# Patch embedding, recurrent layer and top-two routed sixteen-expert feed-forward, 65 tokens

A Trainium2 kernel in raw Bass, and a series of changes to it. Each change is traced through the code, then its result is given.

Each engine walks one common slot number `n`: `step(n)` carries the patch projection, normalisation, recurrence, routing and row sends of 65 tokens, and `step_b` carries 80 expert tiles of 256 rows from slot `AHEAD` - 3 onward. The vector engine picks two experts per token in groups given by `SIZES`, adds the tensor engine's ranks to a running `count`, and turns the counts into an early and a late tile plan. The pool engine scatters normalised rows to `sent` and expert outputs to `back`. The sync engine loads tiles, brings `back` in by chunks of tokens and stores finished chunks, after the vector engine has added them to `h1` with softmax gates. Explicit semaphores, counted per token, group, tile or chunk, order the queues.

## The inputs

The reference program's inputs, by name, type and shape:

~~~text
x: float32 [128, 3, 224, 224]
L0_tok_W: float32 [128, 2352]
L0_tok_b: float32 [128]
L0_tok_class_token: float32 [1, 128]
L0_tok_pos_embed: float32 [65, 128]
L0_attn_W_ih: float32 [512, 128]
L0_attn_W_hh: float32 [512, 128]
L0_attn_b_ih: float32 [512]
L0_attn_b_hh: float32 [512]
L0_ffn_router_w: float32 [16, 128]
L0_ffn_router_b: float32 [16]
L0_ffn_w1: float32 [16, 512, 128]
L0_ffn_b1: float32 [16, 512]
L0_ffn_w2: float32 [16, 128, 512]
L0_ffn_b2: float32 [16, 128]
~~~

## The kernel

This version passes the check below. Parts that the changes do not touch are left out, as marked.

~~~python
from contextlib import ExitStack
import numpy as np
import concourse.bass as bass
from concourse import mybir
P = 128
B, C, IMG, GRID, HID = 128, 3, 224, 8, 128
PATCH = IMG // GRID
IN_D = C * PATCH * PATCH
T = GRID * GRID + 1
KC = IN_D // P
KREST = IN_D - KC * P
KBIAS = 64
KS = 8
E, FF = 16, 512
FC = FF // P
TOKENS = T * B
HALVES = 2
ROWS = HALVES * P
CAP = TOKENS + ROWS
TILES_B = (2 * TOKENS - E) // ROWS + E
ROW = HID + 2
EPS = 1e-5
W_SCALE = 1024.0
G_SCALE = 256.0
E_SCALE = 256.0
PIECE = 256
PIECES = E * 2 * FF // PIECE
TWICE = 16
NE = 7
UG = 8
SIZES = [8] * 6 + [6, 4, 4, 3]
EARLY_GROUPS = 6
THIN = 4
THREE = 3
EARLY = 32
SINGLE_IN, SINGLE_DOWN = 16, 5
AHEAD = 64
assert EARLY <= -(-(2 * P * sum(SIZES[:EARLY_GROUPS]) - E * (ROWS - 1)) // ROWS)
NX = 4
NPOS = 4
NP = 24
NO_ROW = float(1 << 20)
CHUNK = 6
EARLIER, BETWEEN, AHEAD_OF_END = 5, 6, 3
FIRST_SPAN, SECOND_SPAN = 32, 54
CHUNKS = [(t, min(CHUNK, T - t)) for t in range(0, BETWEEN * CHUNK, CHUNK)]
CHUNKS += [(t, min(CHUNK, T - t)) for t in range(BETWEEN * CHUNK, T, CHUNK)]
NB = 4
FIRST_IN = EARLY + E
SECOND_IN = (2 * P * SECOND_SPAN - E) // ROWS + E
BACK_AT = (52, 57, 62, 67, 71, 74)
assert EARLIER * CHUNK <= FIRST_SPAN and (BETWEEN + AHEAD_OF_END) * CHUNK <= SECOND_SPAN
assert (2 * P * FIRST_SPAN - E) // ROWS + E <= FIRST_IN
NO = 12
C_ID, C_TRI, C_ONE, C_IOTA, C_EBASE, C_TOK, C_BSC, C_POW, C_J = np.cumsum([0, P, P, P, UG * E, E, T, 4, 1]).tolist()
C_END = C_J + 1
def constants():
# ... lines 58 to 61 left out
    c[:, C_IOTA:C_EBASE] = np.tile(np.arange(E) - E, UG)
    c[:, C_EBASE:C_TOK] = np.arange(E) * CAP
    c[:, C_TOK:C_BSC] = 2 * (T * np.arange(P)[:, None] + np.arange(T))
    c[:, C_POW] = -0.5
    c[:, C_BSC:C_POW] = [0.5, 0.5, 1.0, 0.5]
    c[:, C_J] = ROWS * np.arange(P)
    return c
def tower(nc, x, w, w_rest, cls, pos, w_ih, w_hh, b_ih, b_hh, rw, rb, we, b1, b2, const, out):
    F32, F16, I32 = mybir.dt.float32, mybir.dt.float16, mybir.dt.int32
    ALU, ACT, AX = mybir.AluOpType, mybir.ActivationFunctionType, mybir.AxisListType
    ctx = ExitStack()
    with ctx:
        def sb(name, shape, dt=F32):
            return ctx.enter_context(nc.sbuf_tensor(name, shape, dt))
        def sem(name):
            return ctx.enter_context(nc.semaphore(name))
        sent = nc.dram_tensor("sent", [E * CAP + ROWS, ROW], F32, kind="Internal").ap()
        back = nc.dram_tensor("back", [2 * TOKENS, HID], F32, kind="Internal").ap()
# ... lines 80 to 86 left out
        def piece_of_field(words):
            spent[0] += words
            return field[:, spent[0] - words:spent[0]]
        def chunks_of_field():
            return piece_of_field(KS * P // 2).bitcast(F16).rearrange("p (a b) -> p a b", a=KS)
# ... lines 92 to 123 left out
        GATE_AT = (1, 0, 4, 2)
# ... lines 125 to 166 left out
        def part(words):
            used[0] += words
            return arena[:, used[0] - words:used[0]]
# ... lines 170 to 176 left out
        pair = [ctx.enter_context(nc.psum_tensor(f"pair{i}", [P, 1024], F32)) for i in range(4)]
# ... lines 178 to 182 left out
        def ps_hT(t):
            return ps_h[:, 0:P] if t < T - 1 else ps_T[:, 0:P]
        def ps_logits(a, b):
            return ps_logit[:, a * E:b * E]
        def alternates(j, single):
            return j >= single and j % 2 == 1
        def previous(j, single):
            return max([i for i in range(j) if alternates(i, single) == alternates(j, single)], default=None)
        def ps_in(j):
            return bank[6 if alternates(j, SINGLE_IN) else 0][:, 0:ROWS]
        def ps_down(j):
            return bank[4 if alternates(j, SINGLE_DOWN) else 1][:, 0:HALVES * HID]
        def ps_up(n, half):
            return bank[(3, 7, 2, 5)[2 * (n % 2) + half]]
        def ps_ranks(g, a, b):
            return (ps_rank[:, a * E:b * E] if ready(g) <= AHEAD else ps_logit[:, (UG + a) * E:(UG + b) * E])
# ... lines 199 to 216 left out
        h_ps, h1_done = sem("h_ps"), sem("h1_done")
        yn_done = sem("yn_done")
        yT_ps, yT_done = sem("yT_ps"), sem("yT_done")
        logit_ps = sem("logit_ps")
        r_logits, r_dve, r_rank = sem("r_logits"), sem("r_dve"), sem("r_rank")
        ids_done = sem("ids_done")
        sent_done = [sem(f"sent_done{i}") for i in range(NP)]
        ex_in = [sem(f"ex_in{i}") for i in range(NE)]
        ex_hi_done, ex_lo_done = sem("ex_hi_done"), sem("ex_lo_done")
# ... lines 226 to 241 left out
        N_FIRST, N_WEIGHTS, N_CONST = 2, 4, 3
        R_MASK, R = 12, 16
        GROUPS = len(SIZES)
        STARTS = np.cumsum([0] + SIZES).tolist()
        def slots(step, tile, steps_first=False):
            for n in range(-5, AHEAD + TILES_B + 4):
                if n <= AHEAD or steps_first:
                    step(n)
                if n >= AHEAD - 3:
                    tile(n - AHEAD)
                if n > AHEAD and not steps_first:
                    step(n)
        def tiles_planned(eng, j):
            if j == 0:
                eng.wait_ge(early_done, 2)
            if j == EARLY:
                eng.wait_ge(late_done, 2)
        def place(t):
            g = max(i for i in range(GROUPS) if STARTS[i] <= t)
            return g, t - STARTS[g]
        def quick(g):
            return SIZES[g] < UG
        def slot_of(t, usual, *late):
            return t + usual if t < T - len(late) else late[t - T + len(late)]
        def shifts(t):
            return slot_of(t, 1, AHEAD + 2)
        def transposes_y(t):
            return slot_of(t, 2, AHEAD + 2, AHEAD + 3)
        def logits_at(t):
            return slot_of(t, 2, AHEAD + 3, AHEAD + 4)
        def starting(g):
            return logits_at(STARTS[g + 1] - 1) + 1
        def pieces_at(g):
            return starting(g) + (1 if starting(g) >= AHEAD else 0)
        def slots_taken(g):
            return 2 if quick(g) else 6 if g < THIN else 4
        def ready(g):
            return pieces_at(g) + slots_taken(g)
        def routed(g):
            return ready(g) + (1 if g < THIN else 0)
        def token_at(slots, n):
            return next((t for t in range(max(n - 5, 0), min(n, T - 1) + 1) if slots(t) == n), -1)
        def send_slots():
            slots, n, room = {}, 0, 0
            for t in range(T):
                for choice in range(2):
                    first = routed(place(t)[0]) + 1
                    if first > n or room == 0:
                        n = max(first, n + 1)
                        room = 2 if n < PIECES - TWICE else 3 if n < AHEAD else 4
                    slots.setdefault(n, []).append((t, choice))
                    room -= 1
            return slots
        PLAN_A, PLAN_B = ready(EARLY_GROUPS - 1), ready(GROUPS - 1)
        assert PLAN_A + 7 <= AHEAD - 3 and PLAN_B + 8 <= AHEAD + EARLY - 3
        def pieces_of(n):
            first = 2 * n if n < TWICE else n + TWICE
            return [p for p in range(first, first + (2 if n < TWICE else 1)) if 0 <= p <= PIECES - 1]
        def through(eng, s, t):
            eng.wait_ge(s, (t + 1))
        SOFTMAX = ((0, FIRST_SPAN, ready(3) + 4), (FIRST_SPAN, SECOND_SPAN, ready(6) + 2))
        LOADS = {**{at: m for m, at in enumerate(BACK_AT)}, 76: 6, 78: 7, 80: 8}
        STORES = {at + 9: m for m, at in enumerate(BACK_AT)}
        SINGLY, TWO = ((0,), (1,), (2,), (3,), (4, 5)), ((0, 1), (2, 3), (4, 5))
        SCALED = {at + 2 + k: (m, i) for m, at in enumerate(BACK_AT) for k, i in enumerate(SINGLY if m < 3 else TWO)}
        ADDED = {at + 4 + k: (m, i) for m, at in enumerate(BACK_AT) for k, i in enumerate(TWO)}
        SUMMED = {at + 7 + k: (m, k) for m, at in enumerate(BACK_AT) for k in range(2)}
        def tiles_landed(eng, tiles):
            for q in range(NO):
                eng.wait_ge(y_out[q], 16 * HALVES * len(range(q, tiles, NO)))
        def norms(n):
            there = [k for k, t in ((0, n + 2), (1, n - 1)) if 0 <= t <= T - 1]
            return slice(there[0], there[-1] + 1) if there else None
        def normed(n):
            return (n + 3)
        def rows_of(region, row):
            return region[bass.ds(row, ROWS), :].rearrange("(p a) w -> p a w", a=HALVES)
        def rows_sent(eng, t):
            eng.wait_ge(sent_done[t % NP], (t // NP + 1) * 32)
        def patches_in(eng, t):
            eng.wait_ge(x_in[(t - 1) % NX], ((t - 1) // NX + 1) * 32)
        block = ctx.enter_context(nc.Block())
        @block.sync
        def _(sp):
            at_row, at_expert, at_pad = (sp.alloc_register(name) for name in ("at_row", "at_expert", "at_pad"))
            def load_patches(t):
                q = (t - 1) % NX
                row = (t - 1) * IN_D
                here = x[bass.ds(row, KC * P), :].rearrange("(p c) b -> p c b", c=KC)
                if t <= 2:
                    sp.dma_start(xraw[q][:, KS:KC, :], here[:, KS:KC, :]).then_inc(x_in[q], 16)
                else:
                    sp.dma_start(xraw[q][:, 0:KC, :], here).then_inc(x_in[q], 16)
                sp.dma_start(xraw[q][0:KREST, KC, :], x[bass.ds(row + KC * P, KREST), :]
                             ).then_inc(x_in[q], 16)
                if t <= 2:
# ... lines 338 to 342 left out
            def step(n):
# ... lines 344 to 352 left out
                if 0 <= t <= T - 1:
                    if t >= NPOS:
                        through(sp, h0_done, t - NPOS)
                    sp.dma_start(posr[:, t % NPOS, :],
                                 pos[bass.ds(t, 1), :].rearrange("a h -> (a h)").partition_broadcast(P)
                                 ).then_inc(pos_in[t % NPOS], 16)
                if n == -4:
# ... lines 360 to 365 left out
                for piece in pieces_of(n + 2):
                    if piece >= NE:
                        through(sp, ex_lo_done, piece - NE)
                    sp.dma_start(ex_raw[:, piece % NE, :], we[:, bass.ds(piece * PIECE, PIECE)]
                                 ).then_inc(ex_in[piece % NE], 16)
                if n == 10:
                    sp.wait_ge(setup_dve, 2)
                    sp.dma_start(rows_of(sent, E * CAP), pad[:, :, :]).then_inc(pads, 16)
                e = n - PLAN_B - 4
                if 0 <= e <= E - 1:
                    if e == 0:
                        sp.wait_ge(pad_rows, 1)
                    sp.reg_load(at_pad, padi[0:1, e:e + 1])
                    row = sp.snap(at_pad, min_val=0, max_val=E * CAP - ROWS)
                    sp.dma_start(rows_of(sent, row), pad[:, :, :]).then_inc(pads, 16)
            def load_back(m):
                t, size = CHUNKS[m]
                if m >= NB:
                    through(sp, add_b, m - NB)
                sp.dma_start(bk[m % NB][:, 0:2 * size, :], back.rearrange("(b r) h -> b r h", r=2 * T)
                             [:, 2 * t:2 * (t + size), :]).then_inc(bk_in[m % NB], 16)
            def store_out(m):
                t, size = CHUNKS[m]
                through(sp, add_b, m)
                sp.dma_start(out[:, t:t + size, :], h1[:, t:t + size, :]).then_inc(out_done, 16)
            def step_b(n):
                j = n + 3
                if 0 <= j <= TILES_B - 1:
                    if j == 0:
                        sp.wait_ge(tok_done, (T - 1 - 3))
                        sp.wait_ge(lo_done, (T - 1 - 3))
                        for t in range(STARTS[EARLY_GROUPS] - NP, STARTS[EARLY_GROUPS]):
                            rows_sent(sp, t)
                    if j == EARLY:
                        for t in range(T - NP, T):
                            rows_sent(sp, t)
                        sp.wait_ge(pads, 16 * (E + 1))
# ... lines 403 to 406 left out
                    sp.reg_load(at_row, tabi[0:1, 1, j:j + 1])
                    row = sp.snap(at_row, min_val=0, max_val=E * CAP)
                    sp.dma_start(xt[j % 4], rows_of(sent, row)).then_inc(xt_in[j % 4], 16)
                j = n + 1
                if 0 <= j <= TILES_B - 1:
                    if j == 0:
                        sp.wait_ge(tok_done, (T - 1))
                        sp.wait_ge(lo_done, (T - 1))
                    if j >= 4:
                        through(sp, y_done, j - 4)
                    sp.reg_load(at_expert, tabi[0:1, 0, j:j + 1])
                    e = sp.snap(at_expert, min_val=0, max_val=E - 1)
                    sp.dma_start(b2r[:, j % 4, :],
                                 b2[bass.ds(e, 1), :].rearrange("a h -> (a h)").partition_broadcast(P)
                                 ).then_inc(b2_in[j % 4], 16)
                if n in STORES:
                    store_out(STORES[n])
                if n in LOADS:
                    if LOADS[n] == 0:
                        sp.wait_ge(ex_lo_done, PIECES)
                        through(sp, h0_done, T - 1)
                        tiles_landed(sp, FIRST_IN)
                    if LOADS[n] == EARLIER:
                        tiles_landed(sp, SECOND_IN)
                    load_back(LOADS[n])
            slots(step, step_b)
            tiles_landed(sp, TILES_B)
            for m in range(BETWEEN + AHEAD_OF_END, len(CHUNKS)):
                load_back(m)
            for m in range(BETWEEN, len(CHUNKS)):
                store_out(m)
            sp.wait_ge(out_done, 16 * len(CHUNKS))
        @block.scalar
        def _(act):
            expert_of = act.alloc_register("expert_of")
            act.dma_start(ws[:, 0:KC - KS, :], w[:, KS:KC, :]).then_inc(w_in, 16)
            act.dma_start(ws[0:KBIAS + 1, KC - KS, :], w_rest).then_inc(w_in, 16)
            act.dma_start(ws_raw, w[:, 0:KS, :]).then_inc(ws_in, 16)
            act.wait_ge(setup_dve, 1)
            act.activation(tc[:, 0:1], c2[:, 0:1], ACT.Tanh)
            act.wait_ge(w_in, 32)
            act.activation(ws[:, 0:KC - KS, :], ws[:, 0:KC - KS, :], ACT.Copy, scale=W_SCALE)
            act.activation(ws[0:KBIAS + 1, KC - KS, :], ws[0:KBIAS + 1, KC - KS, :], ACT.Copy,
                           scale=W_SCALE).then_inc(setup_act, 1)
            act.wait_ge(ws_in, 16)
            act.activation(whi[:, :, :], ws_raw, ACT.Copy, scale=W_SCALE).then_inc(setup_act, 1)
            def split(t, a, b):
                q, r = (t - 1) % NX, (t - 1) % 2
                return act.activation(xhi[r][:, a:b, :], xraw[q][:, a:b, :], ACT.Copy)
            def recurrent_weights():
                act.wait_ge(first_in, 16 * N_FIRST)
                act.wait_ge(weights_in, 16 * N_WEIGHTS)
                act.activation(wih_hi[:, :, :], wih, ACT.Copy, scale=G_SCALE)
                act.activation(whh_hi[:, :, :], whh, ACT.Copy, scale=0.5 * G_SCALE)
                act.activation(tri16[:, :], cst[:, C_TRI:C_ONE], ACT.Copy)
                act.activation(ones16[:, :], cst[:, C_ONE:C_IOTA], ACT.Copy).then_inc(setup_act, 1)
            def step(n):
# ... lines 464 to 473 left out
                if t >= 0:
                    through(act, yT_ps, t)
                    if t >= 2:
                        through(act, logit_ps, t - 2)
# ... lines 478 to 497 left out
                if t >= 0:
                    through(act, shift_done, t)
                    if t >= NP:
                        rows_sent(act, t - NP)
                    act.activation(pay[:, t % NP, 0:HID], h1[:, t, :], ACT.Identity, bias=shift2[:, t % 2:t % 2 + 1],
                                   scale=rstd[:, 1:2]).then_inc(yn_done, 1)
                t = n + 2
                if 0 <= t <= T - 1:
# ... lines 506 to 509 left out
                for p in pieces_of(n):
                    act.wait_ge(ex_in[p % NE], (p // NE + 1) * 16)
                    flat_hi = ex_hi[:, :, :, :].rearrange("p e m f -> p (e m f)")
                    piece = ex_raw[:, p % NE, :]
                    act.activation(flat_hi[:, bass.ds(p * PIECE, PIECE)], piece, ACT.Copy, scale=E_SCALE)
                    act.activation(piece, piece, ACT.Copy, scale=E_SCALE).then_inc(ex_hi_done, 1)
                for k, (t0, t1, at) in enumerate(SOFTMAX):
                    if n == at + 1:
                        exponents(k, t0, t1)
            def exponents(k, t0, t1):
                act.wait_ge(under, 2 * (k + 1))
                act.activation(lg[:, t0:t1, :], lg[:, t0:t1, :], ACT.Exp)
                act.activation(top[:, 1, t0:t1], top[:, 1, t0:t1], ACT.Exp).then_inc(exp_done, 1)
            def scale_second(m, which):
                t, size = CHUNKS[m]
                act.wait_ge(bk_in[m % NB], 16 * (m // NB + 1))
                for i in which:
                    last = act.activation(bk[m % NB][:, 2 * i + 1, :], bk[m % NB][:, 2 * i + 1, :], ACT.Identity,
                                          scale=gates[:, 1, t + i:t + i + 1])
                if which[-1] == size - 1:
                    last.then_inc(scaled_second, 1)
            def gelu(n, half, e):
                act.wait_ge(up_ps, 2 * n + half + 1)
                up = ps_up(n, half)
                for i in range(2):
                    cols = slice(i * ROWS, (i + 1) * ROWS)
                    last = act.activation(up[:, cols], up[:, cols], ACT.Gelu,
                                          bias=b1s[:, bass.ds(e * FC + 2 * half + i, 1)], scale=1.0 / E_SCALE)
                last.then_inc(gelu_done, 1)
            def round_off(n):
                act.wait_ge(gelu_done, 2 * n + 2)
                if n >= 4:
                    through(act, down_ps, n - 4)
                act.activation(hhi[n % 4], pair[n % 2][:, :], ACT.Copy).then_inc(hhi_done, 1)
# ... lines 544 to 563 left out
        def _(dve):
# ... lines 565 to 577 left out
            def constants_in():
                dve.memset(sums[:, :, :], 0.0)
                dve.memset(clipped[:, :], 0.0)
                dve.memset(bases[:, 2 * E:], float(E * CAP)).then_inc(tabs_clear, 1)
                dve.wait_ge(first_in, 16 * N_FIRST)
                dve.wait_ge(weights_in, 16 * N_WEIGHTS)
# ... lines 584 to 598 left out
            def step(n):
                t = n + 1
                if 0 <= t <= T - 1:
                    through(dve, xT_hi_done, t)
                    dve.tensor_tensor(xT_lo[:, t % 2, :], ps_T[:, 0:P], xT_hi[:, t % 2, :],
                                      ALU.subtract).then_inc(xT_lo_done, 1)
                for g in range(GROUPS):
                    if starting(g) == n:
                        route_logits(g, STARTS[g], SIZES[g])
                t0, t1 = n + 2, n - 1
                pre, post = 0 <= t0 <= T - 1, 0 <= t1 <= T - 1
# ... lines 610 to 637 left out
                if both:
                    ins.then_inc(moments, 1)
                    dve.wait_ge(moments, normed(n))
                    dve.tensor_scalar(veps[:, both], mv[:, both, 1], EPS, None, ALU.add).then_inc(veps_done, 1)
                if 0 <= n <= T - 1:
                    through(dve, gates_done, n)
# ... lines 644 to 648 left out
                def shift_of(t):
                    dve.wait_ge(rstd_done, normed(t + 1))
                    dve.scalar_tensor_tensor(shift2[:, t % 2:t % 2 + 1], mv[:, 1, 0:1], -1.0, rstd[:, 1:2], ALU.mult,
                                             ALU.mult).then_inc(shift_done, 1)
# ... lines 653 to 664 left out
                    dve.scalar_tensor_tensor(h2[:, n % 2, :], gate[:, 2, :], 1.0, tc[:, :], ALU.add,
                                             ALU.mult).then_inc(h_done, 1)
                    through(dve, h_hi_done, n)
                    through(dve, h_done, n)
                    dve.tensor_tensor(h2_lo[:, n % 2, :], h2[:, n % 2, :], h2_hi[:, n % 2, :],
                                      ALU.subtract).then_inc(h_lo_done, 1)
                    rest_of_choice(n)
                t = token_at(shifts, n)
                if t + 2 > T - 2:
                    shift_of(t)
                t = n + 4
                if 1 <= t <= T - 1:
                    q, r = (t - 1) % NX, (t - 1) % 2
                    dve.wait_ge(hi_done, t)
                    dve.tensor_tensor(xlo[r][:, :, :], xraw[q][:, 0:KS, :], xhi[r][:, :, :],
                                      ALU.subtract).then_inc(lo_done, 1)
                if n == -2:
                    constants_in()
                if n > T - 1:
                    routing(n)
                    rest_of_choice(n)
                if n == PLAN_B:
                    dve.wait_ge(r_dve, R * GROUPS)
                    dve.tensor_copy(padi[:, :], count[0:1, :]).then_inc(pad_rows, 1)
                for span, g in enumerate((3, 6)):
                    if n == ready(g) + 1:
                        dve.wait_ge(r_dve, g * R + R_MASK + 2)
                        whole_tiles(plan_a, span)
                for late in (False, True):
                    k = n - (PLAN_B if late else PLAN_A)
                    if 0 <= k <= (6 if late else 8):
                        plan_piece(k, late)
                for k, (t0, t1, at) in enumerate(SOFTMAX):
                    if n == at:
                        below_most(t0, t1)
            class Group:
                def __init__(self, g, t0, m, count):
                    self.g, self.m, self.count = g, m, count
                    self.L = lg[:, t0:t0 + m, :]
                    self.D, self.K, self.L2, self.iota = (
                        a[:, 0:m, :] for a in (below, cand, rest, cst[:, C_IOTA:C_EBASE].rearrange(
                            "p (t e) -> p t e", e=E)))
                    self.OH = [oh[:, k, 0:m, :] for k in range(2)]
                    self.most = [top[:, k, t0:t0 + m] for k in range(2)]
                    self.which = (tag[:, t0:t0 + m, 1], second[:, 0:m])
                def by(self, ins):
                    ins.then_inc(r_dve, 1)
                    self.count += 1
                def seen(self):
                    dve.wait_ge(r_dve, self.g * R + self.count)
                def wide(self, row):
                    return row.unsqueeze(2).to_broadcast([P, self.m, E])
                def find(self, k, q):
                    def most():
                        self.by(dve.tensor_reduce(self.most[k], q, AX.X, ALU.max))
                    def less():
                        self.by(dve.tensor_tensor(self.D, q, self.wide(self.most[k]), ALU.subtract))
                    def candidates():
                        self.by(dve.scalar_tensor_tensor(lines(self.K), lines(self.D), 0.0, lines(self.iota),
                                                         ALU.is_ge, ALU.mult))
                    def first():
                        self.by(dve.tensor_reduce(self.which[k], self.K, AX.X, ALU.min))
                    def mask():
                        self.by(dve.tensor_tensor(self.OH[k], self.iota, self.wide(self.which[k]), ALU.is_equal))
                    return most, less, candidates, first, mask
                def without_first(self):
                    self.by(dve.scalar_tensor_tensor(lines(self.L2), lines(self.OH[0]), -1e30, lines(self.L),
                                                     ALU.mult, ALU.add))
                def both(self):
                    self.by(dve.tensor_tensor(mask16[:, 0:self.m, :], self.OH[0], self.OH[1], ALU.add))
                def choose(self, a, b):
                    steps = (*self.find(0, self.L), self.without_first, *self.find(1, self.L2), self.both)
                    assert len(steps) == R_MASK
                    for step in steps[a:b]:
                        if self.g >= 1 or self.count >= 1:
                            self.seen()
                        step()
            def lines(a):
                return a.rearrange("p t e -> p (t e)")
            def route_logits(g, t0, m):
                dve.wait_ge(logit_ps, (t0 + m))
                if g == 0:
                    dve.wait_ge(const_in, 16 * N_CONST)
                dve.tensor_tensor(lg[:, t0:t0 + m, :], ps_logits(0, m).rearrange("p (t e) -> p t e", e=E),
                                  rbs[:, 0:m, :], ALU.add).then_inc(r_logits, 1)
            def route_choice(g, t0, m, a, b):
                through(dve, r_logits, g)
                Group(g, t0, m, a).choose(a, b)
            def route_ranks(g, t0, m):
                r = Group(g, t0, m, R_MASK)
                dve.wait_ge(r_rank, (g + 1))
                r.by(dve.tensor_tensor(rank[:, 0:m, :], ps_ranks(g, 0, m).rearrange("p (t e) -> p t e", e=E),
                                       count[:, :].unsqueeze(1).to_broadcast([P, m, E]), ALU.add))
                r.seen()
                r.by(dve.tensor_tensor(count[:, :], count[:, :], ps_ranks(g, m, m + 1), ALU.add))
            def route_slots(g, t0, m):
                r = Group(g, t0, m, R_MASK + 2)
                r.seen()
                r.by(dve.tensor_tensor(own[:, :, 0:m, :], rank[:, 0:m, :].unsqueeze(1).to_broadcast([P, 2, m, E]),
                                       oh[:, :, 0:m, :], ALU.mult))
                r.seen()
                if g >= 1:
                    dve.wait_ge(ids_done, g)
                r.by(dve.tensor_reduce(slotf[:, :, 0:m], own[:, :, 0:m, :], AX.X, ALU.add))
                assert r.count == R
            def rest_of_choice(n):
                for g in range(GROUPS):
                    k, steps = n - pieces_at(g), R_MASK // slots_taken(g)
                    if 0 <= k < slots_taken(g) and steps > THREE:
                        route_choice(g, STARTS[g], SIZES[g], k * steps + THREE, (k + 1) * steps)
            def routing(n):
                for g in range(GROUPS):
                    if ready(g) == n:
                        route_ranks(g, STARTS[g], SIZES[g])
                    if routed(g) == n:
                        route_slots(g, STARTS[g], SIZES[g])
                for g in range(GROUPS):
                    k, steps = n - pieces_at(g), R_MASK // slots_taken(g)
                    if 0 <= k < slots_taken(g):
                        route_choice(g, STARTS[g], SIZES[g], k * steps, k * steps + min(steps, THREE))
            done = {False: 0, True: 0}
            LEFT = 2 * E
            ENDS = (1, 0)
            SHIFT = ROWS.bit_length() - 1
            expert, offset, first_row, second_half, third_half = (tab1[:, k:k + 1] for k in range(5))
            def by(late, ins):
                ins.then_inc(plan_b if late else plan_a, 1)
                done[late] += 1
            def seen(late):
                dve.wait_ge(plan_b if late else plan_a, done[late])
            def tiles_of(row, late, more, less):
                by(late, dve.scalar_tensor_tensor(whole[:, 0, :], count[:, :], float(more), less, ALU.add,
                                                  ALU.subtract))
                seen(late)
                by(late, dve.tensor_scalar(whole[:, 1, :], whole[:, 0, :], SHIFT, SHIFT, ALU.logical_shift_right,
                                           ALU.logical_shift_left))
                seen(late)
                by(late, dve.tensor_copy(row, whole[:, 1, :]))
                seen(late)
            def whole_tiles(s, span):
                tiles_of(ceiled[:, span, :], False, ROWS - 1, cst[:, C_EBASE:C_TOK])
            def plan_piece(k, late):
# ... lines 807 to 814 left out
                def prefix(rounds):
                    for i in rounds:
                        there, here = sums[:, i % 2], sums[:, (i + 1) % 2]
                        by(late, dve.tensor_tensor(here[:, LEFT:LEFT + entries], there[:, LEFT:LEFT + entries],
                                                   there[:, LEFT - 2 ** i:LEFT + entries - 2 ** i], ALU.add))
                        seen(late)
                if k == 0:
                    if late:
                        tiles_of(lengths[:, 2 * E:], late, ROWS - 1, base[2])
                    else:
                        dve.wait_ge(r_dve, R * EARLY_GROUPS)
                        dve.wait_ge(tabs_clear, 1)
                        tiles_of(taken[:, 0:E], late, 0, cst[:, C_EBASE:C_TOK])
# ... lines 828 to 891 left out
            def remainder(n):
                through(dve, hhi_done, n)
                dve.tensor_tensor(hlo[n % 4], pair[n % 2][:, :], hhi[n % 4], ALU.subtract).then_inc(hlo_done, 1)
            def step_b(n):
# ... lines 896 to 926 left out
                if n == TILES_B // 2:
                    below_most(SECOND_SPAN, T)
                if 0 <= n - TILES_B // 2 - 2 <= 2:
                    gates_of(0, n - TILES_B // 2 - 2, 0, SECOND_SPAN)
                if n in ADDED:
                    if ADDED[n][1][0] == 0:
# ... lines 933 to 937 left out
            def below_most(t0, t1):
                dve.tensor_tensor(lg[:, t0:t1, :], lg[:, t0:t1, :],
                                  top[:, 0, t0:t1].unsqueeze(2).to_broadcast([P, t1 - t0, E]),
                                  ALU.subtract).then_inc(under, 1)
                dve.tensor_tensor(top[:, 1, t0:t1], top[:, 1, t0:t1], top[:, 0, t0:t1], ALU.subtract
                                  ).then_inc(under, 1)
            def gates_of(span, k, t0, t1):
                if k == 0:
                    dve.wait_ge(exp_done, 2 + span)
                    dve.tensor_reduce(total[:, t0:t1], lg[:, t0:t1, :], AX.X, ALU.add).then_inc(gate_done, 1)
                if k == 1:
                    dve.wait_ge(gate_done, 3 * span + 1)
                    dve.reciprocal(gates[:, 0, t0:t1], total[:, t0:t1]).then_inc(gate_done, 1)
                if k == 2:
                    dve.wait_ge(gate_done, 3 * span + 2)
                    dve.tensor_tensor(gates[:, 1, t0:t1], top[:, 1, t0:t1], gates[:, 0, t0:t1], ALU.mult
                                      ).then_inc(gate_done, 1)
            def add_first(m, which):
                t, size = CHUNKS[m]
                dve.wait_ge(bk_in[m % NB], 16 * (m // NB + 1))
                for i in which:
                    ins = dve.scalar_tensor_tensor(h1[:, t + i, :], bk[m % NB][:, 2 * i, :],
                                                   gates[:, 0, t + i:t + i + 1], h1[:, t + i, :], ALU.mult, ALU.add)
                if which[-1] == size - 1:
                    ins.then_inc(add_a, 1)
            def add_second(m, a, b):
                t, size = CHUNKS[m]
                through(dve, add_a, m)
                through(dve, scaled_second, m)
                here = h1[:, t + a:t + b, :]
                ins = dve.tensor_tensor(here, here, bk[m % NB].rearrange("p (i k) h -> p i k h", k=2)[:, a:b, 1, :],
                                        ALU.add)
                if b == size:
                    ins.then_inc(add_b, 1)
            slots(step, step_b)
            for m in range(BETWEEN, len(CHUNKS)):
                if m == BETWEEN + AHEAD_OF_END:
                    for k in range(3):
                        gates_of(1, k, SECOND_SPAN, T)
                    dve.wait_ge(gate_done, 6)
                add_first(m, range(CHUNKS[m][1]))
                add_second(m, 0, CHUNKS[m][1])
        @block.gpsimd
        def _(pool):
            sends = send_slots()
            def step(n):
                for piece in pieces_of(n - 1):
                    through(pool, ex_hi_done, piece)
                    flat_hi = ex_hi[:, :, :, :].rearrange("p e m f -> p (e m f)")
                    flat_lo = ex_lo[:, :, :, :].rearrange("p e m f -> p (e m f)")
                    here = bass.ds(piece * PIECE, PIECE)
                    pool.tensor_tensor(flat_lo[:, here], ex_raw[:, piece % NE, :], flat_hi[:, here],
                                       ALU.subtract).then_inc(ex_lo_done, 1)
                both = norms(n)
                if both and n <= AHEAD:
                    power(n, both)
                for g in range(GROUPS):
                    if routed(g) + 1 == n:
                        pool.wait_ge(r_dve, (g + 1) * R)
                        if g >= 4:
                            for k in range(STARTS[g - 4], STARTS[g - 3]):
                                rows_sent(pool, k)
                        m, a = SIZES[g], STARTS[g] % NP
                        pool.tensor_copy(slot_own[:, g % 4, :, 0:m], slotf[:, :, 0:m]).then_inc(ids_done, 1)
                        for k in range(STARTS[g], STARTS[g + 1]):
                            if k >= NP:
                                rows_sent(pool, k - NP)
                        pool.tensor_copy(pay[:, a:a + m, HID:ROW], tag[:, STARTS[g]:STARTS[g + 1], :]
                                         ).then_inc(tagged, 1)
                for i, (t, choice) in enumerate(sends.get(n, ())):
                    if both and n > AHEAD and i == 1:
                        power(n, both)
                    g, col = place(t)
                    if choice == 0:
                        pool.wait_ge(ids_done, (g + 1))
                        through(pool, tagged, g)
                        through(pool, yn_done, t)
                    pool.indirect_dma_start(
                        sent, bass.IndirectOffsetOnAxis(ap=slot_own[:, g % 4, choice, col:col + 1], axis=0),
                        pay[:, t % NP, :], None, bounds_check=E * CAP - 1, oob_is_err=False
                    ).then_inc(sent_done[t % NP], 16)
                if both and n > AHEAD and len(sends.get(n, ())) < 2:
                    power(n, both)
            def power(n, both):
                pool.wait_ge(veps_done, normed(n))
                if n - 1 >= 1:
                    through(pool, yn_done, n - 2)
                pool.tensor_tensor(rstd[:, both], veps[:, both],
                                   cst[:, C_POW:C_POW + 1].to_broadcast([P, both.stop - both.start]),
                                   ALU.pow).then_inc(rstd_done, 1)
            def step_b(n):
                j = n - 3
                if 0 <= j <= TILES_B - 1:
                    through(pool, dst_done, j)
                    through(pool, y_done, j)
                    for k in range(HALVES):
                        pool.indirect_dma_start(back, bass.IndirectOffsetOnAxis(ap=dsti[j % NO][:, k:k + 1], axis=0),
                                                yo[j % NO][:, k, :], None, bounds_check=2 * TOKENS - 1,
                                                oob_is_err=False).then_inc(y_out[j % NO], 16)
            slots(step, step_b, steps_first=True)
        @block.tensor
        def _(pe):
            pe.wait_ge(setup_act, 1)
            ident = cst[:, C_ID:C_TRI]
            def project(t, a, b):
                bank_of, q, r = ps_tok[t % 2][:, 0:HID], (t - 1) % NX, (t - 1) % 2
                for c in range(a, b):
                    if c < KS:
                        parts = [(l[r][:, c, :], w_[:, c, :]) for l, w_ in ((xhi, whi), (xhi, wlo), (xlo, whi))]
                    else:
                        rows = slice(0, P if c < KC else KBIAS + 1)
                        parts = [(xraw[q][rows, c, :], ws[rows, c - KS, :])]
                    for k, (l, w_) in enumerate(parts):
                        last = pe.matmul(bank_of, l, w_, start=(c == KS and k == 0), stop=(c == KS - 1 and k == 2))
                return last
            def step(n):
                if 0 <= n <= T - 1:
# ... lines 1055 to 1057 left out
                    for g in range(4):
                        for w_ in (whh_hi, whh_lo):
                            pe.matmul(here[:, g * B:(g + 1) * B], w_[:, g, :], h2_hi[:, (n - 1) % 2, :],
                                      start=False, stop=False, skip_group_check=True)
                    if n >= 1:
                        through(pe, h_lo_done, n - 1)
                    for g in range(4):
                        last = pe.matmul(here[:, g * B:(g + 1) * B], whh_hi[:, g, :], h2_lo[:, (n - 1) % 2, :],
                                         start=False, stop=True, skip_group_check=True)
                    last.then_inc(gates_ps, 1)
                t = n - 1
# ... lines 1069 to 1076 left out
                if t >= 0:
                    through(pe, yn_done, t)
                    if t == T - 2:
                        through(pe, h1_done, T - 1)
                    if 0 <= t + 3 <= T - 1:
                        through(pe, xT_lo_done, t + 3)
                    if t >= 1:
                        through(pe, yT_done, t - 1)
                    pe.transpose(ps_T[:, P:2 * P], pay[:, t % NP, 0:HID], ident).then_inc(yT_ps, 1)
                t = n + 1
                if 0 <= t <= T - 1:
# ... lines 1088 to 1093 left out
                    for g in range(4):
                        for k, (w_, r) in enumerate(((wih_hi, xT_hi), (wih_hi, xT_lo), (wih_lo, xT_hi))):
                            pe.matmul(ps_gate[t % 2][:, g * B:(g + 1) * B], w_[:, g, :], r[:, t % 2, :],
                                      start=(g == 0 and k == 0), stop=False, skip_group_check=True)
                def rank_of(g):
                    m = SIZES[g]
                    pe.wait_ge(r_dve, g * R + R_MASK)
                    if n > PLAN_A + 5 and n <= AHEAD:
                        pe.wait_ge(plan_read, 1)
                    pe.matmul(ps_ranks(g, 0, m), tri16[:, :], mask16[:, 0:m, :], start=True, stop=False,
                              skip_group_check=True)
                    for k in range(1, m + 1):
# ... lines 1106 to 1111 left out
                def transpose_x():
                    t = n + 2
                    if 0 <= t <= T - 1:
                        if t == 0:
                            pe.wait_ge(first_in, 16 * N_FIRST)
                        through(pe, xn_done, t)
                        if t >= 4:
                            through(pe, yT_done, t - 4)
                        pe.transpose(ps_T[:, 0:P], xn[:, t % 2, :], ident).then_inc(xT_ps, 1)
# ... lines 1121 to 1220 left out
def kernel(**inputs):
# ... lines 1222 to 1224 left out
    def whole(v):
        return np.ascontiguousarray(v)
# ... lines 1227 to 1249 left out
    args = {k: nc.dram_tensor(f"in_{k}", list(v.shape), mybir.dt.from_np(v.dtype), kind="ExternalInput").ap()
            for k, v in arrays.items()}
    out = nc.dram_tensor("out_tower", [B, T, HID], mybir.dt.float32, kind="ExternalOutput").ap()
# ... lines 1253 to 1256 left out
~~~

## The check

Each version is built for the chip and then run in the instruction-level simulator with its race detector on. The run must end, and the outputs must be finite and agree with the reference within bounds. A version can fail by a data race (a PSUM bank conflict among them), a semaphore race, a deadlock, NaN or inf, wrong values, a read of memory that it has not written, or a refusal by the build. The simulator fills memory that was never written with NaN and refuses most reads of bytes that still belong to an earlier tile.

## Change 1, to the kernel above

~~~diff
--- before.py
+++ after.py
@@ -28,9 +28,9 @@
 TWICE = 16
 NE = 7
 UG = 8
-SIZES = [8] * 6 + [6, 4, 4, 3]
-EARLY_GROUPS = 6
-THIN = 4
+SIZES = [8] * 5 + [4, 4, 6, 4, 4, 3]
+EARLY_GROUPS = 7
+THIN = 0
 THREE = 3
 EARLY = 32
 SINGLE_IN, SINGLE_DOWN = 16, 5
@@ -292,14 +292,14 @@
                     slots.setdefault(n, []).append((t, choice))
                     room -= 1
             return slots
-        PLAN_A, PLAN_B = ready(EARLY_GROUPS - 1), ready(GROUPS - 1)
+        PLAN_A, PLAN_B = ready(EARLY_GROUPS - 1) + 2, ready(GROUPS - 1)
         assert PLAN_A + 7 <= AHEAD - 3 and PLAN_B + 8 <= AHEAD + EARLY - 3
         def pieces_of(n):
             first = 2 * n if n < TWICE else n + TWICE
             return [p for p in range(first, first + (2 if n < TWICE else 1)) if 0 <= p <= PIECES - 1]
         def through(eng, s, t):
             eng.wait_ge(s, (t + 1))
-        SOFTMAX = ((0, FIRST_SPAN, ready(3) + 4), (FIRST_SPAN, SECOND_SPAN, ready(6) + 2))
+        SOFTMAX = ((0, FIRST_SPAN, ready(3) + 4), (FIRST_SPAN, SECOND_SPAN, ready(7) + 2))
         LOADS = {**{at: m for m, at in enumerate(BACK_AT)}, 76: 6, 78: 7, 80: 8}
         STORES = {at + 9: m for m, at in enumerate(BACK_AT)}
         SINGLY, TWO = ((0,), (1,), (2,), (3,), (4, 5)), ((0, 1), (2, 3), (4, 5))
@@ -686,7 +686,7 @@
                 if n == PLAN_B:
                     dve.wait_ge(r_dve, R * GROUPS)
                     dve.tensor_copy(padi[:, :], count[0:1, :]).then_inc(pad_rows, 1)
-                for span, g in enumerate((3, 6)):
+                for span, g in enumerate((3, 7)):
                     if n == ready(g) + 1:
                         dve.wait_ge(r_dve, g * R + R_MASK + 2)
                         whole_tiles(plan_a, span)
@@ -989,6 +989,10 @@
                     pool.tensor_tensor(flat_lo[:, here], ex_raw[:, piece % NE, :], flat_hi[:, here],
                                        ALU.subtract).then_inc(ex_lo_done, 1)
                 both = norms(n)
+                ahead = sends_ahead(n)
+                for t, choice in ahead:
+                    through(pool, yT_ps, n - 2)
+                    send(t, choice)
                 if both and n <= AHEAD:
                     power(n, both)
                 for g in range(GROUPS):
@@ -1004,20 +1008,26 @@
                                 rows_sent(pool, k - NP)
                         pool.tensor_copy(pay[:, a:a + m, HID:ROW], tag[:, STARTS[g]:STARTS[g + 1], :]
                                          ).then_inc(tagged, 1)
-                for i, (t, choice) in enumerate(sends.get(n, ())):
+                for i, (t, choice) in enumerate(sends.get(n, ())[len(ahead):]):
                     if both and n > AHEAD and i == 1:
                         power(n, both)
-                    g, col = place(t)
-                    if choice == 0:
-                        pool.wait_ge(ids_done, (g + 1))
-                        through(pool, tagged, g)
-                        through(pool, yn_done, t)
-                    pool.indirect_dma_start(
-                        sent, bass.IndirectOffsetOnAxis(ap=slot_own[:, g % 4, choice, col:col + 1], axis=0),
-                        pay[:, t % NP, :], None, bounds_check=E * CAP - 1, oob_is_err=False
-                    ).then_inc(sent_done[t % NP], 16)
+                    send(t, choice)
                 if both and n > AHEAD and len(sends.get(n, ())) < 2:
                     power(n, both)
+            def sends_ahead(n):
+                if n > AHEAD or len(sends.get(n, ())) < 3:
+                    return []
+                return [(t, choice) for t, choice in sends[n][:1] if routed(place(t)[0]) + 1 < n]
+            def send(t, choice):
+                g, col = place(t)
+                if choice == 0:
+                    pool.wait_ge(ids_done, (g + 1))
+                    through(pool, tagged, g)
+                    through(pool, yn_done, t)
+                pool.indirect_dma_start(
+                    sent, bass.IndirectOffsetOnAxis(ap=slot_own[:, g % 4, choice, col:col + 1], axis=0),
+                    pay[:, t % NP, :], None, bounds_check=E * CAP - 1, oob_is_err=False
+                ).then_inc(sent_done[t % NP], 16)
             def power(n, both):
                 pool.wait_ge(veps_done, normed(n))
                 if n - 1 >= 1:
~~~

The change regroups the routed tokens through `SIZES`, `EARLY_GROUPS` and `THIN`, shifts `PLAN_A` and the second span's group to match, and lets the pool engine issue one send before `power`. Two things are to be checked: whether `count` covers exactly the tokens below `SECOND_SPAN` when `whole_tiles` reads it for the second span, and whether `yT_ps` reaches `n - 1` without needing that step's `power`.

`SIZES` now gives `STARTS` 0, 8, 16, 24, 32, 40, 44, 48, 54, 58, 62, 65, so group 7 ends before token 54, which is `SECOND_SPAN`. `ready(7)` is 56 + 2 = 58, so `whole_tiles(plan_a, 1)` stands in slot 59 behind `r_dve` at 7 * 16 + 14 = 126, the increment of group 7's update of `count`. Group 8 updates `count` in slot 62, later in the same queue and behind the `seen` that follows the first read. The snapshot covers tokens 0 to 53 exactly.

In slot n the pool waits for `yT_ps` at n - 1, the transpose of token n - 2, which `transposes_y` puts in slot n. That token's `shift_of` waits for `rstd_done` at `normed(n - 1)` = n + 2. The first `power` is in slot -2, so `power(n - 1)`, issued one slot earlier, brings that count. The transpose also waits for `xT_lo_done` of token n + 1, which `norms` serves in slot n - 1. `sends_ahead` demands `routed(place(t)[0]) + 1 < n`, so the send's `ids_done` and `tagged` come from copies already issued. The scalar engine's `rows_sent(act, t - NP)` before `yn_done` of token n - 2 needs the sends of token n - 26, which `send_slots` puts in earlier slots. None of these waits needs `power(n)`.

Verdict: it passes the check.

Result: the version passed the check.

## Change 2, to the kernel above

~~~diff
--- before.py
+++ after.py
@@ -430,10 +430,11 @@
                         tiles_landed(sp, SECOND_IN)
                     load_back(LOADS[n])
             slots(step, step_b)
+            store_out(BETWEEN)
             tiles_landed(sp, TILES_B)
             for m in range(BETWEEN + AHEAD_OF_END, len(CHUNKS)):
                 load_back(m)
-            for m in range(BETWEEN, len(CHUNKS)):
+            for m in range(BETWEEN + 1, len(CHUNKS)):
                 store_out(m)
             sp.wait_ge(out_done, 16 * len(CHUNKS))
         @block.scalar
~~~

The change moves the store of chunk `BETWEEN` ahead of the final `tiles_landed` wait and the last `load_back` calls on the sync queue. Two things are to be checked: whether `add_b` reaches `BETWEEN + 1` without depending on any load that the sync queue issues later, and whether each chunk is stored exactly once so that `out_done` reaches `16 * len(CHUNKS)`.

`store_out(6)` waits for `add_b` at 7. Chunks 0 to 5 give six increments inside the slots, and the seventh comes from `add_second(6, ...)`, the first turn of the vector queue's last loop. That turn needs `bk_in[2]` at 32, the second load of buffer 2. `LOADS` has `76: 6`, and tile slots run to 83, so `load_back(6)` was issued inside `slots(step, step_b)`, itself waiting only for `add_b` at 3. `scale_second(6, ...)` waits for the same load. The gates of tokens 36 to 41 come from `gates_of(0, k, 0, SECOND_SPAN)` in tile slots 42 to 44. The loads still to be issued are 9 and 10, and the vector queue reaches chunk 9 only after chunk 6, so no circle forms.

`STORES` has keys 61, 66, 71, 76, 80 and 83, all within the slots, for chunks 0 to 5. The new line stores chunk 6, and `range(BETWEEN + 1, len(CHUNKS))` stores 7 to 10. That makes eleven stores of 16, equal to the awaited 176, with each chunk once. Chunk 6's columns `h1[:, 36:42, :]` are final at `add_b` 7.

Verdict: it passes the check.

Result: the version passed the check.

## Change 3, on top of change 1

~~~diff
--- before.py
+++ after.py
@@ -292,7 +292,7 @@
                     slots.setdefault(n, []).append((t, choice))
                     room -= 1
             return slots
-        PLAN_A, PLAN_B = ready(EARLY_GROUPS - 1) + 2, ready(GROUPS - 1)
+        PLAN_A, PLAN_B = ready(EARLY_GROUPS - 1), ready(GROUPS - 1)
         assert PLAN_A + 7 <= AHEAD - 3 and PLAN_B + 8 <= AHEAD + EARLY - 3
         def pieces_of(n):
             first = 2 * n if n < TWICE else n + TWICE
@@ -686,7 +686,7 @@
                 if n == PLAN_B:
                     dve.wait_ge(r_dve, R * GROUPS)
                     dve.tensor_copy(padi[:, :], count[0:1, :]).then_inc(pad_rows, 1)
-                for span, g in enumerate((3, 7)):
+                for span, g in enumerate((3, 6)):
                     if n == ready(g) + 1:
                         dve.wait_ge(r_dve, g * R + R_MASK + 2)
                         whole_tiles(plan_a, span)
~~~

The change starts the early plan two slots sooner and takes the second `whole_tiles` snapshot after group 6 instead of group 7. Two things are to be checked: whether the `plan_read` wait that `rank_of` makes after `PLAN_A + 5` is always released without needing that rank, and whether `ceiled[:, 1, :]` counts every token below `SECOND_SPAN`, as `tiles_landed(sp, SECOND_IN)` assumes.

`PLAN_A` is now `ready(6)` = 50 + 2 = 52, so `rank_of` waits for `plan_read` in tensor slots 58 to 64. Group 7 has `ready(7)` = 58, and `rank_of` bounds its wait by `n <= AHEAD`, the test that `ps_ranks` makes on `ready(g)`: its rank stands in slot 58 and waits. Ranks up to slot `PLAN_A + 5` = 57 go without the wait, which places the plan's read of that bank, the one that raises `plan_read` in lines left out, in `plan_piece` 6 or later. Piece 6 is in vector slot 58, after `routing(58)`.

`routing(58)` calls `route_ranks(7, ...)`, which waits for `r_rank` at 8. Groups 0 to 6 gave 7. The eighth increment follows the rank matmuls, which wait for `plan_read`, whose piece is queued behind `route_ranks`. The Trainium skill's PSUM page calls VectorE's queue strict FIFO, so the circle is closed.

The snapshot in slot 53 holds a second fault: group 6 ends before token 48, so tokens 48 to 53 are missing from `ceiled[:, 1, :]`. In the printed lines `SECOND_IN` is awaited only in tile slot 74, which is never reached.

Verdict: it deadlocks.

Result: the version deadlocked.

~~~text
DeadlockException: Deadlock detected!
simulate(): machine quiescent with 22 timeline(s) still parked — deadlock:
  Core 0: DVE waits for PE, PE waits for DVE.
  Core 0: DVE is stuck at I-9205 (TensorTensor, kernel.py:756): r_rank (Sem148) is 7 and must be >= 8. PE I
~~~

## Change 4, to the kernel above

~~~diff
--- before.py
+++ after.py
@@ -299,7 +299,7 @@
             return [p for p in range(first, first + (2 if n < TWICE else 1)) if 0 <= p <= PIECES - 1]
         def through(eng, s, t):
             eng.wait_ge(s, (t + 1))
-        SOFTMAX = ((0, FIRST_SPAN, ready(3) + 4), (FIRST_SPAN, SECOND_SPAN, ready(6) + 2))
+        SOFTMAX = ((0, FIRST_SPAN, ready(3) + 4), (FIRST_SPAN, SECOND_SPAN, ready(7) + 2))
         LOADS = {**{at: m for m, at in enumerate(BACK_AT)}, 76: 6, 78: 7, 80: 8}
         STORES = {at + 9: m for m, at in enumerate(BACK_AT)}
         SINGLY, TWO = ((0,), (1,), (2,), (3,), (4, 5)), ((0, 1), (2, 3), (4, 5))
~~~

The change moves the second softmax span's `below_most` and `exponents` from slots set by `ready(6)` to slots set by `ready(7)`. Two things are to be checked: whether `exp_done` reaches 2 before `gates_of` must read the exponents without a circular wait between the vector and scalar queues, and whether no routing step still needs the original `lg` and `top` of that span when `below_most` overwrites them.

`ready(7)` is 60 + 2 = 62, so `below_most(32, 54)` now ends vector `step(64)` and `exponents(1, 32, 54)` ends scalar `step(65)`. `exponents` waits for `under` at 4: two increments come from slot 44 and two from slot 64, while the last span's `below_most` is in tile slot 40, common slot 104. Without `steps_first`, `slots` places `step(64)` before tile 0, and `step(65)` after tile 1. The vector instructions therefore stand ahead of their tiles 0 and 1, and `below_most` itself waits for nothing. The first `gates_of` is in tile slot 42, common slot 106, where it waits for `exp_done` at 2, given in slots 45 and 65. No circle arises.

Tokens 32 to 53 belong to groups 4, 5 and 6. Their `find` steps read `lg` and write `top`; group 6 does so in slots 56 and 57. In slot 58 `route_ranks` and `route_slots` read `rank`, `count` and `oh`, not `lg`. Group 7 starts at token 54, so its choice in slots 60 and 61 touches other columns. Overwriting columns 32 to 53 in slot 64 thus follows their last use by the routing.

Verdict: it passes the check.

Result: the version passed the check.
